# A change to a kernel

A Trainium2 kernel in raw Bass. Each change is traced through the code before it is run; then its result is given, and at the end why.

## The inputs

From the reference program:

~~~python
kernel_name = 'mk_gnn_resnorm_d2_gnn_r8_3ee653'
~~~

The reference program's inputs, by name, type and shape:

~~~text
x: float32 [6250, 64]
src: int32 [200000]
dst: int32 [200000]
edge_type_32: int32 [200000]
edge_weight: float32 [200000]
L0_gnn_weight: float32 [4, 64, 64]
L0_gnn_w_comp: float32 [32, 4]
L0_gnn_bias: float32 [64]
L1_gnn_W: float32 [64, 64]
L1_gnn_b: float32 [64]
~~~

## The kernel

This version passes the check below. Parts that the changes do not touch are left out, as marked.

~~~python
import concourse.bass as bass
from concourse import mybir
from contextlib import ExitStack
N = 6250
E = 200000
D = 64
R = 32
B = 4
P = 128
CH = 8
U = 3
WIN = 44
CHUNKS = -(-E // P)
ITERS = CHUNKS // (CH * U)
TAIL = CHUNKS - ITERS * CH * U
GROUPS = ITERS * U + 1
BLOCKS = -(-CHUNKS // P)
LEFT = CHUNKS - (BLOCKS - 1) * P
TURN = 4
TURNS = -(-BLOCKS // TURN)
STEPS = (ITERS + 1) * U
TILES = -(-N // P)
WB = 107
DEG_WIN = 2 * P
NPAD = TILES * P + max(WIN, WB)
BATCH = 7
BATCHES = TILES // BATCH
HALF = B // 2
EXTRA = -(-N // WIN)
DENSE = U * CH
QUAD = 4
QUADS = CH // QUAD
QUARTERS = U * QUADS
DENSE_CHUNKS = ITERS * DENSE
SPREAD = 7
LANE = P // QUAD
LEAST = 91
BLK = TILES * WB
# ... lines 39 to 44 left out
TURNED_AT = (11, 20, 29, 39, 48, 57)
# ... lines 46 to 53 left out
OPEN = (8, 18, 27, 36, 46, 55)
# ... lines 55 to 58 left out
BANKS = 4
# ... lines 60 to 73 left out
        last = max([e for e in QUOTA if TURNED_AT[e] + 2 <= i], default=0)
# ... lines 75 to 82 left out
    rest = []
# ... lines 84 to 88 left out
UNITS = [unit for step in range(ITERS * U) for unit in VISITS[step]] + LEFT_OVER + REST
BEGUN = [sum(len(VISITS[m]) for m in range(n)) for n in range(ITERS * U + 1)]
# ... lines 91 to 115 left out
LAST = N - (TILES - 1) * P
def gnn_two_layers(nc, x, src, dst, etype, eweight, w0, w_comp, bias0, w1, bias1, out):
    f32 = mybir.dt.float32
    i32 = mybir.dt.int32
# ... lines 120 to 123 left out
    AX = mybir.AxisListType
    table = nc.dram_tensor("x1_table", (TILES * P, D), f32, kind="Internal").ap()
# ... lines 126 to 128 left out
    SRC, DST, TYPE, WEIGHT = range(4)
    COLUMN = {SRC: 0, DST: 1, WEIGHT: 2}
    ctx = ExitStack()
    with ctx:
# ... lines 133 to 136 left out
        def sem(name):
            return ctx.enter_context(nc.semaphore(name))
        ident = sb("ident", [P, P])
        ones = sb("ones", [P, P + 1])
# ... lines 141 to 149 left out
        worst = sb("worst", [P, 2])
        last_offsets = sb("last_offsets", [1, ITERS])
        edges = sb("edges", [P, 3, CHUNKS])
        sources, dests, weights = (edges[:, COLUMN[a], :] for a in (SRC, DST, WEIGHT))
# ... lines 154 to 170 left out
        deg_iota = ones[:, 1:P + 1].bitcast(f16)
# ... lines 172 to 193 left out
        dst_by_group = setup_words(2 * P * CH).bitcast(i32).rearrange("p (h e) -> p h e", h=2)
        key_iota_f = setup_words(2 * KEYS).rearrange("p (v t) -> p v t", t=2)
        key_pairs = setup_words(KEYS).bitcast(f16).rearrange("p (v t) -> p v t", t=2)
        diag = setup_words(4 * P).rearrange("p (d e) -> p d e", d=4)
# ... lines 198 to 204 left out
        first_lanes = setup_words(2 * CH * LANE).rearrange("p (h c l) -> p h c l", h=2, l=LANE)
        first_nodes = setup_words(2 * CH * SPREAD).rearrange("p (h c w) -> p h c w", h=2, w=SPREAD)
# ... lines 207 to 216 left out
        base = first_room[0:1, key_words_at[3] + CHUNKS:key_words_at[3] + CHUNKS + GROUPS]
# ... lines 218 to 220 left out
        not_early = sb("not_early", [1, 1])
        early_flag = sb("early_flag", [1, 1], i32)
        bounds = sb("bounds", [1, 5])
        zero = sb("zero", [P, 1])
# ... lines 225 to 232 left out
        x_nodes = sb("x_nodes", [P, TILES, D])
        room = sb("room", [P, 2 * BLK])
        edge_rows = room[:, 0:3 * BLOCKS * P].rearrange("p (a t e) -> p a t e", a=3, t=BLOCKS)
        blocks_out = room[:, :].rearrange("p (b h w) -> p b h w", b=2, h=TILES)
        h_nodes = room[:, 0:TILES * D].rearrange("p (t f) -> p t f", f=D)
        partials = sb("partials", [P, 2, WB])
        acc_room = sb("acc_room", [P, HALF * NPAD])
        acc0 = acc_room[:, 0:HALF * NPAD].rearrange("p (b n) -> p b n", b=HALF)
# ... lines 241 to 266 left out
        std = sb("std", [P, BATCH])
# ... lines 268 to 272 left out
        turn_ps = [types_ps, coefs_ps]
# ... lines 274 to 285 left out
        node_ps = pb("node_ps", [P, 512])
# ... lines 287 to 289 left out
        window_ps, parts_ps = sums_ps[0], sums_ps[1]
        y_ps = [window_ps, parts_ps]
        deg_keys_ps = sums_ps[2]
        x_loaded = sem("x_loaded")
        params_loaded = sem("params_loaded")
        dst_loaded = sem("dst_loaded")
        consts_ready = sem("consts_ready")
        pool_step = sem("pool_step")
        params_zeroed = sem("params_zeroed")
        diag_ready = sem("diag_ready")
        bases_spread = sem("bases_spread")
        passes_ready = sem("passes_ready")
        start_step = sem("start_step")
        bases_read = sem("bases_read")
        base_ready = sem("base_ready")
        base_again = sem("base_again")
        rows_loaded = {a: sem(f"rows_loaded{a}") for a in (SRC, DST, WEIGHT)}
        rows_are_float = {a: sem(f"rows_are_float{a}") for a in (SRC, DST)}
        types_loaded = [sem(f"types_loaded{r}") for r in range(2)]
        type_step = sem("type_step")
# ... lines 310 to 315 stand in the diff
        idx_ready = sem("idx_ready")
        gathers_begun = sem("gathers_begun")
        counts_reset = sem("counts_reset")
# ... lines 319 to 342 left out
        early_step = sem("early_step")
        early_ready = sem("early_ready")
# ... lines 345 to 351 left out
        firsts_ready = sem("firsts_ready")
        row_counted = sem("row_counted")
        rows_known = sem("rows_known")
        keys_spread = sem("keys_spread")
        window_keys_ready = sem("window_keys_ready")
# ... lines 357 to 390 left out
        deg_iota_ready = sem("deg_iota_ready")
        degs_summed = sem("degs_summed")
        degs_taken = sem("degs_taken")
        y_stored = sem("y_stored")
# ... lines 395 to 409 left out
        START_ITERS = [(i0, min(i0 + 512 // DENSE, ITERS)) for i0 in range(0, ITERS, 512 // DENSE)]
        START_BANKS = [dense_ps[0][:, :], node_ps[:, :], parts_ps[:, :], window_ps[:, 400:512]]
        def slot_is_free(step):
            return step + FREE - (U - 1)
        def load_passes(engine):
            engine.wait_ge(passes_ready, 1)
            return engine.value_load(n_passes[0:1, 0:1], min_val=1, max_val=EXTRA + 1)
        def load_early(engine):
            engine.wait_ge(early_ready, 1)
            return engine.value_load(early_flag[0:1, 0:1], min_val=0, max_val=1)
        def turned_before(h):
# ... lines 421 to 439 stand in the diff
                load_rows(sp, a)
            sp.wait_ge(params_zeroed, 2)
            for j in range(4):
                sp.dma_start(wc_blocks[R * j:R * j + R, j, 0:B], w_comp[:, :]).then_inc(params_loaded, 16)
            for h in range(2):
                sp.dma_start(w0_sb[D * h:D * h + D, :, :], w0[HALF * h:HALF * h + HALF].rearrange("b i o -> i b o")).then_inc(params_loaded, 16)
            sp.dma_start(w1_deg[0:D, 0:D], w1[:, :]).then_inc(params_loaded, 16)
            for h in range(2):
                sp.dma_start(w1_twice[D * h:D * h + D, :], w1[:, :]).then_inc(params_loaded, 16)
# ... lines 449 to 455 stand in the diff
            passes = load_passes(sp)
            early = load_early(sp)
            whole_types = etype[0:ITERS * U * CH * P].rearrange("(i q c e) -> i q c e", q=QUARTERS, c=4, e=P)
            last_types = etype[ITERS * U * CH * P:CHUNKS * P].rearrange("(c e) -> c e", e=P)
# ... lines 460 to 469 left out
            def store_block(b, h):
                done = tiles_done(h)
                sp.wait_ge(chunk_copied, b * DENSE + DENSE + FREE_BANKS)
                sp.dma_start(block_table[bass.ds(b * P, P), done * WB:BLK],
                             blocks_out[:, h % 2, done:TILES, :].rearrange("p h w -> p (h w)")).then_inc(blocks_stored[h % 2], 16)
# ... lines 475 to 492 left out
            with sp.If(early == 1):
# ... lines 494 to 510 left out
                at = BEGUN[-1] + n_early_slots
# ... lines 512 to 516 left out
            with sp.If(early == 0):
                with sp.Fori(0, passes) as k:
                    for i in range(2):
                        load_types(k, i, i)
                    with sp.Fori(0, ITERS // 2 - 1) as m:
                        for r in range(2):
                            load_types(k, m * 2 + (r + 2), r)
                    load_types(k, ITERS - 1, 0)
                    load_last_types(k, 1)
                sp.sem_inc(room_free, 1)
# ... lines 527 to 534 stand in the diff
            nc.gpsimd.memset(ident[:, :], 0.0).then_inc(pool_step, 1)
            pool.wait_ge(pool_step, 2)
            nc.gpsimd.affine_select(out=ident[:, :], in_=ident[:, :], compare_op=ALU.not_equal, fill=1.0, base=0,
                                    pattern=[[-1, P]], channel_multiplier=1).then_inc(consts_ready, 1)
            nc.gpsimd.iota(node_of_deg[:, :], pattern=[[0, 1]], base=0, channel_multiplier=1,
                           allow_small_or_imprecise_dtypes=True).then_inc(row_counted, 1)
            nc.gpsimd.iota(window_row[:, :, :], pattern=[[0, B], [1, WIN]], base=1, channel_multiplier=0,
                           allow_small_or_imprecise_dtypes=True).then_inc(row_counted, 1)
            nc.gpsimd.iota(places[:, 0, 0, :, :], pattern=[[SPREAD, B], [0, WIN]], base=0, channel_multiplier=0,
                           allow_small_or_imprecise_dtypes=True).then_inc(row_counted, 1)
            nc.gpsimd.iota(type_steps, pattern=[[0, 4], [1, R]], base=0, channel_multiplier=0,
                           allow_small_or_imprecise_dtypes=True).then_inc(consts_ready, 1)
            nc.gpsimd.iota(win_iota_sb[:, :], pattern=[[1, WIN]], base=0, channel_multiplier=0,
                           allow_small_or_imprecise_dtypes=True).then_inc(consts_ready, 1)
            nc.gpsimd.iota(win_steps, pattern=[[WIN, EXTRA]], base=WIN, channel_multiplier=0,
                           allow_small_or_imprecise_dtypes=True).then_inc(consts_ready, 1)
# ... lines 551 to 561 stand in the diff
                for j in range(chunks):
# ... lines 563 to 568 stand in the diff
                pool.sem_inc(gathers_begun, 1)
                pool.inc_swdge_sem(rows_gathered, PER_PASS, mode="sub")
# ... lines 571 to 583 stand in the diff
            with pool.Fori(0, passes) as k:
                gather_all(0, k)
            early = load_early(pool)
            def preset(b):
                ts = tiles_of(b)
                pool.wait_ge(x1_normed, b + 1)
                nc.gpsimd.tensor_tensor(h_nodes[:, ts, :], x_nodes[:, ts, :], bias1_bc[:, :].unsqueeze(1).to_broadcast([P, BATCH, D]),
# ... lines 591 to 610 left out
        def _(act):
            load_rows(act, SRC)
            edge = P * CH
            act.dma_start(next_first[:, 0, :], dst[edge:edge + P * edge].rearrange("(g e) -> g e", e=edge)[:, 0:4]).then_inc(nexts_loaded, 16)
            last = GROUPS - 2 - P
            act.dma_start(next_first[0:last, 1, :],
                          dst[(P + 1) * edge:(P + 1 + last) * edge].rearrange("(g e) -> g e", e=edge)[:, 0:4]).then_inc(nexts_loaded, 16)
            act.dma_start(next_first[last:last + 1, 1, 0:1],
# ... lines 619 to 640 stand in the diff
                act.wait_ge(rows_read, step + 1 + FREE)
                act.wait_ge(group_summed, step - 1 + FREE)
                nc.scalar.copy(parts[:, q, :, :], parts_ps[:, 0:QUADS * D].rearrange("p (k f) -> p k f", f=D)).then_inc(part_copied, count)
            def take_root(layer, b):
                act.wait_ge(var_ready, layer * BATCHES + b + 1)
                nc.scalar.activation(std[:, :], var_eps[:, :], ACT.Sqrt).then_inc(std_ready, 1)
# ... lines 647 to 650 left out
            def store_x1(b):
                act.wait_ge(x1_normed, b + 1)
                act.dma_start(table[b * BATCH * P:(b + 1) * BATCH * P, :].rearrange("(t p) f -> p t f", p=P),
                              x_nodes[:, tiles_of(b), :]).then_inc(x1_stored, 16)
            def clear_upper(b):
                act.wait_ge(nodes_out, b + 1)
                cols = slice(b * BATCH * P, (b + 1) * BATCH * P)
                nc.scalar.copy(acc1[D:P, cols], zero[D:P, 0:1].to_broadcast([P - D, BATCH * P])).then_inc(upper_cleared, 1)
            def copy_self(b, part, bank):
                t0, t1 = ((0, 4), (4, BATCH))[part]
# ... lines 661 to 692 left out
            with act.If(early == 1):
                def index(i, s):
                    index_group(rows_read, i * U + s, i * U + s, s, CH, 1)
# ... lines 696 to 709 left out
                for i in range(FIRST_REGULAR, ITERS):
                    turned = TURNED_AT.index(i - 1) if i - 1 in TURNED_AT else None
# ... lines 712 to 750 left out
            with act.If(early == 0):
# ... lines 752 to 765 left out
                with act.Fori(0, passes) as k:
                    step0 = (k + passes) * STEPS
# ... lines 768 to 777 left out
        def _(pe):
            pe.sem_inc(group_summed, FREE)
            pe.sem_inc(rows_read, FREE)
# ... lines 781 to 838 stand in the diff
            early = load_early(pe)
            def look_up_coefs(step, s, chunks, count):
                pe.wait_ge(types_hot, step + 1 + FREE_TYPES)
# ... lines 842 to 913 left out
            def transform(layer, b, bank):
                for t in range(BATCH):
                    cols = slice((b * BATCH + t) * P, (b * BATCH + t + 1) * P)
                    if layer == 0:
                        to = bank[:, t * D:(t + 1) * D]
# ... lines 919 to 923 left out
            def turn_x1(b, part, bank):
                t0, t1 = ((0, 4), (4, BATCH))[part]
# ... lines 926 to 972 left out
            with pe.If(early == 1):
# ... lines 974 to 992 left out
                for i in range(FIRST_REGULAR, ITERS):
                    turns = TURNED_AT.index(i) if i in TURNED_AT else None
                    turned = TURNED_AT.index(i - 1) if i - 1 in TURNED_AT else None
# ... lines 996 to 1054 left out
                bank = dense_ps[len(UNITS) % BANKS]
# ... lines 1056 to 1063 left out
            with pe.If(early == 0):
# ... lines 1065 to 1073 left out
                pe.wait_ge(window_added, passes * STEPS + FREE)
# ... lines 1075 to 1083 left out
                with pe.Fori(0, passes) as k:
# ... lines 1085 to 1087 left out
                    with pe.Fori(0, ITERS) as i:
# ... lines 1089 to 1091 left out
                pe.wait_ge(window_added, passes * 2 * STEPS + FREE)
                for b in range(BATCHES):
                    if b:
                        pe.wait_ge(nodes_read, BATCHES + b)
# ... lines 1096 to 1102 stand in the diff
            dve.wait_ge(params_zeroed, 1)
            for j in range(4):
                nc.vector.memset(wc_blocks[R * j:R * j + R, j, B:B + 1], 1.0)
            nc.vector.memset(deg_columns[:, :], 1.0)
            nc.vector.memset(deg_of_groups[:, :], 0.0)
            nc.vector.memset(zero[:, :], 0.0)
            nc.vector.memset(w1_deg[0:D, D:D + 1], 0.0)
            nc.vector.memset(w1_deg[D:D + 1, 0:D], 0.0)
            nc.vector.memset(w1_deg[D:D + 1, D:D + 1], 1.0).then_inc(params_zeroed, 1)
# ... lines 1112 to 1140 left out
            known_step(nc.vector.scalar_tensor_tensor(node_of_row[:, :], basis_of_row[:, :], -float(LANE), node_of_deg[:, :], ALU.mult, ALU.add))
            whole_parts(basis_of_row[:, :], node_of_row[:, :], SPREAD)
            known_step(nc.vector.scalar_tensor_tensor(node_of_row[:, :], basis_of_row[:, :], -float(SPREAD), node_of_row[:, :], ALU.mult, ALU.add))
            known_step(nc.vector.tensor_scalar(basis_of_row[:, :], basis_of_row[:, :], float(SPREAD), None, ALU.mult))
            row_of = places[:, 0, 0, :, :]
            known_step(nc.vector.tensor_scalar(row_of, row_of, basis_of_row[:, 0:1], None, ALU.is_equal))
            known_step(nc.vector.tensor_tensor(window_row[:, :, :], window_row[:, :, :], row_of, ALU.mult))
            known_step(nc.vector.tensor_scalar(window_row[:, :, :], window_row[:, :, :], -1.0, None, ALU.add))
# ... lines 1149 to 1155 stand in the diff
                nc.vector.tensor_reduce(lo_of[0:n, h, :], of_chunks, AX.X, ALU.min)
                nc.vector.tensor_reduce(hi_of[0:n, h, :], of_chunks, AX.X, ALU.max)
                nc.vector.tensor_copy(first_of[0:n, h, :], of_chunks[:, :, 0]).then_inc(start_step, 1)
            dve.wait_ge(start_step, 3)
            for h in range(2):
                n = P if h == 0 else GROUPS - P
                nc.vector.tensor_reduce(lo[0:n, h:h + 1], lo_of[0:n, h, :], AX.X, ALU.min)
                nc.vector.tensor_reduce(hi[0:n, h:h + 1], hi_of[0:n, h, :], AX.X, ALU.max).then_inc(start_step, 1)
            dve.wait_ge(start_step, 5)
            nc.vector.tensor_tensor(span[:, :], hi[:, :], lo[:, :], ALU.subtract).then_inc(start_step, 1)
            dve.wait_ge(start_step, 6)
            dve.wait_ge(consts_ready, 6)
            for h in range(2):
                nc.vector.tensor_scalar(diag[:, h, :], ident[:, :], lo[:, h:h + 1], None, ALU.mult).then_inc(diag_ready, 1)
                nc.vector.tensor_scalar(diag[:, 2 + h, :], ident[:, :], span[:, h:h + 1], None, ALU.mult).then_inc(diag_ready, 1)
            nc.vector.tensor_copy(first_lanes, first_of[:, :, :].unsqueeze(3).to_broadcast([P, 2, CH, LANE])).then_inc(firsts_ready, 1)
            nc.vector.tensor_copy(first_nodes, first_of[:, :, :].unsqueeze(3).to_broadcast([P, 2, CH, SPREAD])).then_inc(firsts_ready, 1)
# ... lines 1173 to 1210 left out
            whole = GROUPS - 1
# ... lines 1212 to 1219 left out
            nc.vector.tensor_scalar(deg_keys[0:rows, whole:GROUPS], deg_keys_ps[0:rows, whole:GROUPS], node_of_deg[0:rows, 0:1], None,
                                    ALU.add).then_inc(window_keys_ready, 1)
            for b, at in enumerate(TURNED_AT):
                last = nc.vector.tensor_reduce(least_behind[:, b:b + 1], first_base[0:1, (at - 1) * U + 1:GROUPS], AX.X, ALU.min)
            last.then_inc(early_step, 1)
            dve.wait_ge(early_step, 1)
            for b in range(BATCHES - 1):
                nc.vector.tensor_scalar(reached[:, b:b + 1], least_behind[:, b:b + 1], float((b + 1) * BATCH * P), None, ALU.is_lt)
                at = (OPEN[b] - 1) * U
                last = nc.vector.tensor_scalar(reached[:, BATCHES - 1 + b:BATCHES + b], first_base[0:1, at:at + 1],
                                               float((b + 1) * BATCH * P - WB), None, ALU.is_gt)
            last.then_inc(early_step, 1)
            dve.wait_ge(early_step, 2)
            nc.vector.tensor_reduce(not_early[:, :], reached[:, :], AX.X, ALU.add).then_inc(early_step, 1)
            dve.wait_ge(early_step, 3)
# ... lines 1235 to 1270 stand in the diff
            nc.vector.tensor_tensor(wc_rest, wc_blocks[:, :, :], wc_part[0][:, :, :], ALU.subtract).then_inc(wc_step, 1)
            dve.wait_ge(wc_step, 1)
            nc.vector.tensor_copy(wc_part[1][:, :, :], wc_rest).then_inc(wc_ready, 1)
# ... lines 1274 to 1280 stand in the diff
            early = load_early(dve)
            def take_locals():
                nc.vector.tensor_tensor(tail_local[:, :], dests[:, DENSE_CHUNKS:CHUNKS], first_base[:, GROUPS - 1:GROUPS].to_broadcast([P, TAIL]),
                                        ALU.subtract).then_inc(windows_known, 1)
                nc.vector.tensor_copy(base_int[:, :], first_base[0:1, :]).then_inc(windows_known, 1)
                for n, (bank, (i0, i1)) in enumerate(zip(START_BANKS, START_ITERS)):
                    cols = slice(i0 * DENSE, i1 * DENSE)
                    dve.wait_ge(starts_spread, n + 1)
                    nc.vector.tensor_tensor(dests[:, cols], dests[:, cols], bank[:, 0:(i1 - i0) * DENSE], ALU.subtract).then_inc(chunks_local, 1)
                dve.wait_ge(windows_known, 2)
                dve.wait_ge(starts_spread, len(START_ITERS) + 1)
                nc.vector.tensor_tensor(dests[:, DENSE_CHUNKS:CHUNKS], dests[:, DENSE_CHUNKS:CHUNKS], window_ps[:, 508:508 + TAIL],
                                        ALU.subtract).then_inc(chunks_local, 1)
                dve.wait_ge(chunks_local, len(START_ITERS) + 1)
            def take_starts():
                dve.wait_ge(starts_copied, 1)
                nc.vector.tensor_tensor(start_room, starts[0:1, :, :], starts[0:1, :, 0:1].to_broadcast([1, ITERS, DENSE]),
                                        ALU.subtract).then_inc(starts_ready, 1)
                dve.wait_ge(starts_ready, 1)
                nc.vector.tensor_scalar(offsets[:, :, :], start_room, 0.0, float(WB - SPREAD), ALU.max, ALU.min).then_inc(offsets_ready, 1)
            def make_keys(piece):
# ... lines 1302 to 1306 left out
                hi, rest, to_next = key_room[0][:, 0:n, :], key_room[1][:, 0:n, :], key_room[2][:, 0:n, 0:DENSE - 1]
                done = piece * KEY_STEPS
                at = [0]
                def step(instruction):
                    at[0] += 1
                    instruction.then_inc(key_step, 1)
                    dve.wait_ge(key_step, done + at[0])
# ... lines 1314 to 1432 left out
            def first_windows(done):
                whole = (GROUPS - 1) * CH
# ... lines 1435 to 1470 left out
            def end_norm(layer, b):
# ... lines 1472 to 1475 left out
                dve.wait_ge(var_ready, layer * BATCHES + b + 1)
                dve.wait_ge(std_ready, layer * BATCHES + b + 1)
# ... lines 1478 to 1480 left out
                step(nc.vector.scalar_tensor_tensor(rstd[:, :], newton, 1.5, rstd[:, :], ALU.add, ALU.mult), 10)
                if b < BATCHES - 1:
                    step(nc.vector.scalar_tensor_tensor(neg_mean_rstd[:, :], mean[:, :], -1.0, rstd[:, :], ALU.mult, ALU.mult), 11)
                    dve.sem_inc(norm_ready, 1)
                else:
                    step(nc.vector.tensor_tensor(nodes[:, ts, :], nodes[:, ts, :], mean[:, :].unsqueeze(2).to_broadcast([P, BATCH, D]),
                                                 ALU.subtract), 11)
                    nc.vector.tensor_tensor(nodes[:, ts, :], nodes[:, ts, :], rstd[:, :].unsqueeze(2).to_broadcast([P, BATCH, D]),
# ... lines 1489 to 1495 stand in the diff
                ts = tiles_of(b)
                above = acc0[:, 1, b * BATCH * P:b * BATCH * P + BATCH * D].rearrange("p (t f) -> p t f", f=D)
                dve.wait_ge(nodes_out, b + 1)
                nc.vector.tensor_tensor(above, bank[:, 0:BATCH * D].rearrange("p (t f) -> p t f", t=BATCH),
# ... lines 1500 to 1502 left out
                nc.vector.tensor_tensor(x_nodes[:, ts, :], x_nodes[:, ts, :], above, ALU.add).then_inc(x1_step, 1)
                dve.wait_ge(x1_step, 2 * b + 2)
                take_stats(0, b)
            def invert_degs(to, degs, scratch, done):
                nc.vector.tensor_scalar(scratch, degs, 0.0, None, ALU.is_gt)
                nc.vector.tensor_scalar(to, degs, TINY, None, ALU.max).then_inc(deg_step, 1)
                dve.wait_ge(deg_step, done + 1)
                nc.vector.reciprocal(to, to).then_inc(deg_step, 1)
                dve.wait_ge(deg_step, done + 2)
                nc.vector.tensor_tensor(to, to, scratch, ALU.mult).then_inc(deg_step, 1)
                dve.wait_ge(deg_step, done + 3)
            def take_y(b, rows):
                ts = tiles_of(b)
                dve.wait_ge(nodes_out, BATCHES + b + 1)
                nc.vector.tensor_tensor(y_room, rows, inv_deg[:, tiles_of(b)].unsqueeze(2).to_broadcast([P, BATCH, D]), ALU.mult).then_inc(nodes_read, 1)
# ... lines 1518 to 1522 left out
            with dve.If(early == 1):
# ... lines 1524 to 1548 left out
                def find_tiles():
# ... lines 1550 to 1556 left out
                    rows, whole = CH * SPREAD, ITERS * U
# ... lines 1558 to 1753 left out
~~~

## The check

Each version is built for the chip and then run in the instruction-level simulator with its race detector on. The run must end, and the outputs must be finite and agree with the reference within bounds. A version can fail by a data race, a semaphore race, a deadlock, NaN or inf, wrong values, a read of memory that it has not written, or a refusal by the build. The simulator fills memory that was never written with NaN and refuses most reads of bytes that still belong to an earlier tile.

## Change 1, to the kernel above

~~~diff
--- before.py
+++ after.py
@@ -310,6 +310,7 @@
         wc_step = sem("wc_step")
         wc_ready = sem("wc_ready")
         sources_ready = sem("sources_ready")
+        weights_ready = sem("weights_ready")
         acc_zeroed = sem("acc_zeroed")
         rows_turned = sem("rows_turned")
         edges_ready = sem("edges_ready")
@@ -421,19 +422,25 @@
             return sum(at < h for at in TURNED_AT)
         def tiles_of(b):
             return slice(b * BATCH, (b + 1) * BATCH)
+        def even(n):
+            return [(0, n - n % 16), (n - n % 16, n)]
         def load_rows(queue, a):
             to = edge_rows[:, COLUMN[a], :, :] if a == WEIGHT else edge_rows[:, COLUMN[a], :, :].bitcast(i32)
             rows = edge_arrays[a].rearrange("(c e) -> c e", e=P)
             whole = (BLOCKS - 1) * P
-            queue.dma_start(to[:, 0:BLOCKS - 1, :], rows[0:whole, :].rearrange("(t p) e -> p t e", p=P)).then_inc(rows_loaded[a], 16)
+            cuts = (0, TURN, BLOCKS - 1) if a == SRC else (0, BLOCKS - 1)
+            for t0, t1 in zip(cuts, cuts[1:]):
+                queue.dma_start(to[:, t0:t1, :], rows[t0 * P:t1 * P, :].rearrange("(t p) e -> p t e", p=P)).then_inc(rows_loaded[a], 16)
             queue.wait_ge(room_zeroed, 1)
-            queue.dma_start(to[0:LEFT, BLOCKS - 1, :], rows[whole:CHUNKS, :]).then_inc(rows_loaded[a], 16)
+            for p0, p1 in even(LEFT):
+                queue.dma_start(to[p0:p1, BLOCKS - 1, :], rows[whole + p0:whole + p1, :]).then_inc(rows_loaded[a], 16)
         @block.sync
         def _(sp):
             sp.dma_start(dst_by_group[:, 0, :], dst[0:P * P * CH].rearrange("(g e) -> g e", g=P)).then_inc(dst_loaded, 16)
             rest = GROUPS - 1 - P
-            sp.dma_start(dst_by_group[0:rest, 1, :],
-                         dst[P * P * CH:(GROUPS - 1) * P * CH].rearrange("(g e) -> g e", g=rest)).then_inc(dst_loaded, 16)
+            of_rest = dst[P * P * CH:(GROUPS - 1) * P * CH].rearrange("(g e) -> g e", g=rest)
+            for p0, p1 in even(rest):
+                sp.dma_start(dst_by_group[p0:p1, 1, :], of_rest[p0:p1, :]).then_inc(dst_loaded, 16)
             sp.dma_start(dst_by_group[rest:rest + 1, 1, :],
                          dst[(CHUNKS - CH) * P:CHUNKS * P].rearrange("(g e) -> g e", g=1)).then_inc(dst_loaded, 16)
             for a in (DST, WEIGHT):
@@ -449,7 +456,8 @@
             sp.dma_start(bias0_bc[:, :], bias0.rearrange("(a o) -> a o", a=1).to_broadcast([P, D])).then_inc(params_loaded, 16)
             sp.dma_start(bias1_bc[:, :], bias1.rearrange("(a o) -> a o", a=1).to_broadcast([P, D])).then_inc(params_loaded, 16)
             sp.dma_start(x_nodes[:, 0:TILES - 1, :], x[0:(TILES - 1) * P, :].rearrange("(t p) f -> p t f", p=P)).then_inc(x_loaded, 16)
-            sp.dma_start(x_nodes[0:LAST, TILES - 1, :], x[(TILES - 1) * P:N, :]).then_inc(x_loaded, 16)
+            for p0, p1 in even(LAST):
+                sp.dma_start(x_nodes[p0:p1, TILES - 1, :], x[(TILES - 1) * P + p0:(TILES - 1) * P + p1, :]).then_inc(x_loaded, 16)
             for r in range(2):
                 sp.sem_inc(blocks_stored[r], 16)
                 sp.sem_inc(partials_stored[r], 16 * FIRST_PARTIAL[r])
@@ -527,8 +535,9 @@
             sp.wait_ge(y_normed, BATCHES)
             sp.dma_start(out[(BATCHES - 1) * BATCH * P:(TILES - 1) * P, :].rearrange("(t p) f -> p t f", p=P),
                          h_nodes[:, (BATCHES - 1) * BATCH:TILES - 1, :]).then_inc(y_stored, 16)
-            sp.dma_start(out[(TILES - 1) * P:N, :], h_nodes[0:LAST, TILES - 1, :]).then_inc(y_stored, 16)
-            sp.wait_ge(y_stored, 16 * (BATCHES + 1))
+            for p0, p1 in even(LAST):
+                sp.dma_start(out[(TILES - 1) * P + p0:(TILES - 1) * P + p1, :], h_nodes[p0:p1, TILES - 1, :]).then_inc(y_stored, 16)
+            sp.wait_ge(y_stored, 16 * (BATCHES + 2))
         @block.gpsimd
         def _(pool):
             nc.gpsimd.memset(ones[:, 0:P], 1.0).then_inc(pool_step, 1)
@@ -551,11 +560,6 @@
             nc.gpsimd.memset(gathered_rows[:, :, :, D:D + 1], 1.0).then_inc(consts_ready, 1)
             nc.gpsimd.iota(key_iota_f, pattern=[[1, KEYS], [0, 2]], base=0, channel_multiplier=0,
                            allow_small_or_imprecise_dtypes=True).then_inc(consts_ready, 1)
-            nc.gpsimd.memset(acc0[:, :, :], 0.0).then_inc(acc_zeroed, 1)
-            pool.wait_ge(bases_spread, 1)
-            nc.gpsimd.iota(deg_iota, pattern=[[1, DEG_WIN]], base=0, channel_multiplier=0,
-                           allow_small_or_imprecise_dtypes=True).then_inc(deg_iota_ready, 1)
-            passes = load_passes(pool)
             def gather_group(step, s, chunks, rows):
                 pool.wait_ge(idx_ready, step + 1)
                 pool.sem_inc(gathers_begun, 1)
@@ -563,6 +567,12 @@
                     pool.indirect_dma_start(gathered_rows[:, s, j, 0:D], None, rows,
                                             bass.IndirectOffsetOnAxis(ap=idx[:, s, j:j + 1], axis=0)
                                             ).then_inc(rows_gathered[s], 16)
+            for s in range(U):
+                gather_group(s, s, CH, x[:, :])
+            pool.wait_ge(bases_spread, 1)
+            nc.gpsimd.iota(deg_iota, pattern=[[1, DEG_WIN]], base=0, channel_multiplier=0,
+                           allow_small_or_imprecise_dtypes=True).then_inc(deg_iota_ready, 1)
+            passes = load_passes(pool)
             pool.sem_inc(counts_reset, 1)
             def reset_counts(kk):
                 pool.wait_ge(group_summed, kk * STEPS + FREE)
@@ -571,13 +581,17 @@
                 pool.drain().then_inc(counts_reset, 1)
             def gather_all(layer, k):
                 step0 = (k + passes if layer else k) * STEPS
+                rows = table[:, :] if layer else x[:, :]
                 if layer:
                     reset_counts(k + passes)
+                    for s in range(U):
+                        gather_group(step0 + s, s, CH, rows)
                 else:
                     with pool.If(k > 0):
                         reset_counts(k)
-                rows = table[:, :] if layer else x[:, :]
-                with pool.Fori(0, ITERS) as i:
+                        for s in range(U):
+                            gather_group(step0 + s, s, CH, rows)
+                with pool.Fori(1, ITERS) as i:
                     for s in range(U):
                         gather_group(step0 + i * U + s, s, CH, rows)
                 gather_group(step0 + ITERS * U, 0, TAIL, rows)
@@ -619,22 +633,40 @@
                           dst[(GROUPS - 1) * edge:(GROUPS - 1) * edge + 1].rearrange("(g e) -> g e", e=1)).then_inc(nexts_loaded, 16)
             act.dma_start(next_first[last + 1:last + 2, 1, 0:1],
                           dst[CHUNKS * P - 1:CHUNKS * P].rearrange("(g e) -> g e", e=1)).then_inc(nexts_loaded, 16)
-            act.wait_ge(params_zeroed, 2)
-            nc.scalar.activation(std[:, 0:1], zero[:, :], ACT.Sqrt)
-            act.wait_ge(rows_loaded[SRC], 32)
             rows = edge_rows[:, SRC, :, :]
-            nc.scalar.copy(rows[:, 0:BLOCKS - 1, :], rows[:, 0:BLOCKS - 1, :].bitcast(i32)).then_inc(rows_are_float[SRC], 1)
-            nc.scalar.copy(rows[0:LEFT, BLOCKS - 1, :], rows[0:LEFT, BLOCKS - 1, :].bitcast(i32)).then_inc(rows_are_float[SRC], 1)
-            for m, t in enumerate(range(0, BLOCKS, TURN)):
+            def take_sources(m):
+                t = m * TURN
                 n = min(TURN * P, CHUNKS - t * P)
                 act.wait_ge(rows_turned, m + 1)
                 nc.scalar.copy(sources[:, t * P:t * P + n], turn_ps[m % 2][:, 0:n]).then_inc(sources_ready, 1)
-            act.wait_ge(sources_ready, TURNS)
             def index_group(done, step, g, s, chunks, count):
                 act.wait_ge(done, slot_is_free(step))
                 nc.scalar.copy(idx[:, s, 0:chunks], sources[:, bass.ds(g * CH, chunks)]).then_inc(idx_ready, count)
+            act.wait_ge(rows_loaded[SRC], 16)
+            nc.scalar.copy(rows[:, 0:TURN, :], rows[:, 0:TURN, :].bitcast(i32)).then_inc(rows_are_float[SRC], 1)
+            take_sources(0)
+            act.wait_ge(sources_ready, 1)
             for s in range(U):
                 index_group(rows_read, s, s, s, CH, 1)
+            act.wait_ge(rows_loaded[SRC], 64)
+            nc.scalar.copy(rows[:, TURN:BLOCKS - 1, :], rows[:, TURN:BLOCKS - 1, :].bitcast(i32)).then_inc(rows_are_float[SRC], 1)
+            nc.scalar.copy(rows[0:LEFT, BLOCKS - 1, :], rows[0:LEFT, BLOCKS - 1, :].bitcast(i32)).then_inc(rows_are_float[SRC], 1)
+            act.wait_ge(rows_loaded[DST], 48)
+            rows = edge_rows[:, COLUMN[DST], :, :]
+            nc.scalar.copy(rows[:, 0:BLOCKS - 1, :], rows[:, 0:BLOCKS - 1, :].bitcast(i32)).then_inc(rows_are_float[DST], 1)
+            nc.scalar.copy(rows[0:LEFT, BLOCKS - 1, :], rows[0:LEFT, BLOCKS - 1, :].bitcast(i32)).then_inc(rows_are_float[DST], 1)
+            for m in range(1, TURNS):
+                take_sources(m)
+            act.wait_ge(sources_ready, TURNS)
+            act.wait_ge(params_zeroed, 2)
+            nc.scalar.activation(std[:, 0:1], zero[:, :], ACT.Sqrt)
+            for h in range(HALF):
+                last = nc.scalar.copy(acc0[:, h, :], zero[:, 0:1].to_broadcast([P, NPAD]))
+            last.then_inc(acc_zeroed, 1)
+            for m, t in enumerate(range(0, BLOCKS, TURN)):
+                n = min(TURN * P, CHUNKS - t * P)
+                act.wait_ge(rows_turned, 2 * TURNS + m + 1)
+                nc.scalar.copy(weights[:, t * P:t * P + n], turn_ps[m % 2][:, 0:n]).then_inc(weights_ready, 1)
             passes = load_passes(act)
             early = load_early(act)
             def copy_part(step, q, count):
@@ -781,58 +813,60 @@
             pe.sem_inc(dense_summed, FREE_HOTS)
             pe.sem_inc(block_applied, FIRST_APPLIED)
             pe.wait_ge(consts_ready, 6)
-            turned = 0
-            for a in (SRC, DST, WEIGHT):
-                if a == WEIGHT:
-                    pe.wait_ge(rows_loaded[a], 32)
-                else:
-                    pe.wait_ge(rows_are_float[a], 2)
-                for t0 in range(0, BLOCKS, TURN):
-                    if a == SRC and turned >= 2:
-                        pe.wait_ge(sources_ready, turned - 1)
-                    elif turned > TURNS + 1:
-                        pe.wait_ge(edges_ready, turned - TURNS - 1)
-                    for t in range(t0, min(t0 + TURN, BLOCKS)):
-                        n = min(P, CHUNKS - t * P)
-                        last = nc.tensor.transpose(turn_ps[turned % 2][:, (t - t0) * P:(t - t0) * P + n],
-                                                   edge_rows[0:n, COLUMN[a], t, :], ident[0:n, 0:n])
+            def turn_rows(a, banks):
+                for m in banks:
+                    n = (SRC, DST, WEIGHT).index(a) * TURNS + m
+                    if n >= 2 * TURNS + 2:
+                        pe.wait_ge(weights_ready, n - 2 * TURNS - 1)
+                    elif n >= TURNS + 2:
+                        pe.wait_ge(edges_ready, n - TURNS - 1)
+                    elif n >= 2:
+                        pe.wait_ge(sources_ready, n - 1)
+                    for t in range(m * TURN, min(m * TURN + TURN, BLOCKS)):
+                        rows = min(P, CHUNKS - t * P)
+                        at = t % TURN * P
+                        last = nc.tensor.transpose(turn_ps[n % 2][:, at:at + rows], edge_rows[0:rows, COLUMN[a], t, :], ident[0:rows, 0:rows])
                     last.then_inc(rows_turned, 1)
-                    turned += 1
-                if a == SRC:
-                    pe.wait_ge(diag_ready, 4)
-                    for h in range(2):
-                        n = P if h == 0 else GROUPS - P
-                        nc.tensor.matmul(node_ps[:, P * h:P * h + n], ones[:, 0:P], diag[:, h, 0:n], start=True, stop=True)
-                        last = nc.tensor.matmul(node_ps[:, 256 + P * h:256 + P * h + n], ones[:, 0:P], diag[:, 2 + h, 0:n],
-                                                start=True, stop=True)
-                    pe.wait_ge(firsts_ready, 3)
-                    for h in range(2):
-                        last = nc.tensor.matmul(node_ps[:, 452:453], ones[:, 0:P], worst[:, h:h + 1], start=(h == 0), stop=(h == 1))
-                    last.then_inc(bases_spread, 1)
-                    for h in range(2):
-                        n = P if h == 0 else GROUPS - 1 - P
-                        at = P * h
-                        for k in range(QUADS):
-                            firsts = first_lanes[0:n, h, QUAD * k:QUAD * k + QUAD, :].rearrange("p c l -> p (c l)")
-                            nc.tensor.matmul(window_ps[:, k * GROUPS + at:k * GROUPS + at + n], firsts, ident[0:n, 0:n], start=True, stop=True)
-                        firsts = first_nodes[0:n, h, :, :].rearrange("p c w -> p (c w)")
-                        nc.tensor.matmul(deg_keys_ps[0:CH * SPREAD, at:at + n], firsts, ident[0:n, 0:n], start=True, stop=True)
-                    n, at = GROUPS - P, GROUPS - 1
-                    nc.tensor.matmul(window_ps[0:TAIL * LANE, at:at + 1], first_lanes[0:n, 1, CH - TAIL:CH, :].rearrange("p c l -> p (c l)"),
-                                     ident[0:n, n - 1:n], start=True, stop=True)
-                    nc.tensor.matmul(deg_keys_ps[0:TAIL * SPREAD, at:at + 1], first_nodes[0:n, 1, CH - TAIL:CH, :].rearrange("p c w -> p (c w)"),
-                                     ident[0:n, n - 1:n], start=True, stop=True).then_inc(keys_spread, 1)
-                    pe.wait_ge(sources_ready, TURNS)
-                if a == DST:
-                    pe.wait_ge(edges_ready, TURNS)
-                    pe.wait_ge(bases_read, 1)
-                    pe.wait_ge(window_keys_ready, 1)
-                    for bank, (i0, i1) in zip(START_BANKS, START_ITERS):
-                        nc.tensor.matmul(bank[:, 0:(i1 - i0) * DENSE], ident[:, 0:1].to_broadcast([P, P]),
-                                         dests[:, i0 * DENSE:i1 * DENSE], start=True, stop=True).then_inc(starts_spread, 1)
-                    nc.tensor.matmul(window_ps[:, 508:508 + TAIL], ident[:, 0:1].to_broadcast([P, P]),
-                                     dests[:, DENSE_CHUNKS:CHUNKS], start=True, stop=True).then_inc(starts_spread, 1)
-            pe.wait_ge(edges_ready, 2 * TURNS)
+            pe.wait_ge(rows_are_float[SRC], 1)
+            turn_rows(SRC, range(1))
+            pe.wait_ge(diag_ready, 4)
+            for h in range(2):
+                n = P if h == 0 else GROUPS - P
+                nc.tensor.matmul(node_ps[:, P * h:P * h + n], ones[:, 0:P], diag[:, h, 0:n], start=True, stop=True)
+                last = nc.tensor.matmul(node_ps[:, 256 + P * h:256 + P * h + n], ones[:, 0:P], diag[:, 2 + h, 0:n],
+                                        start=True, stop=True)
+            pe.wait_ge(firsts_ready, 3)
+            for h in range(2):
+                last = nc.tensor.matmul(node_ps[:, 452:453], ones[:, 0:P], worst[:, h:h + 1], start=(h == 0), stop=(h == 1))
+            last.then_inc(bases_spread, 1)
+            for h in range(2):
+                n = P if h == 0 else GROUPS - 1 - P
+                at = P * h
+                for k in range(QUADS):
+                    firsts = first_lanes[0:n, h, QUAD * k:QUAD * k + QUAD, :].rearrange("p c l -> p (c l)")
+                    nc.tensor.matmul(window_ps[:, k * GROUPS + at:k * GROUPS + at + n], firsts, ident[0:n, 0:n], start=True, stop=True)
+                firsts = first_nodes[0:n, h, :, :].rearrange("p c w -> p (c w)")
+                nc.tensor.matmul(deg_keys_ps[0:CH * SPREAD, at:at + n], firsts, ident[0:n, 0:n], start=True, stop=True)
+            n, at = GROUPS - P, GROUPS - 1
+            nc.tensor.matmul(window_ps[0:TAIL * LANE, at:at + 1], first_lanes[0:n, 1, CH - TAIL:CH, :].rearrange("p c l -> p (c l)"),
+                             ident[0:n, n - 1:n], start=True, stop=True)
+            nc.tensor.matmul(deg_keys_ps[0:TAIL * SPREAD, at:at + 1], first_nodes[0:n, 1, CH - TAIL:CH, :].rearrange("p c w -> p (c w)"),
+                             ident[0:n, n - 1:n], start=True, stop=True).then_inc(keys_spread, 1)
+            pe.wait_ge(rows_are_float[SRC], 3)
+            turn_rows(SRC, range(1, TURNS))
+            pe.wait_ge(rows_are_float[DST], 2)
+            turn_rows(DST, range(TURNS))
+            pe.wait_ge(rows_loaded[WEIGHT], 48)
+            turn_rows(WEIGHT, range(TURNS))
+            pe.wait_ge(edges_ready, TURNS)
+            pe.wait_ge(bases_read, 1)
+            pe.wait_ge(window_keys_ready, 1)
+            for bank, (i0, i1) in zip(START_BANKS, START_ITERS):
+                nc.tensor.matmul(bank[:, 0:(i1 - i0) * DENSE], ident[:, 0:1].to_broadcast([P, P]),
+                                 dests[:, i0 * DENSE:i1 * DENSE], start=True, stop=True).then_inc(starts_spread, 1)
+            nc.tensor.matmul(window_ps[:, 508:508 + TAIL], ident[:, 0:1].to_broadcast([P, P]),
+                             dests[:, DENSE_CHUNKS:CHUNKS], start=True, stop=True).then_inc(starts_spread, 1)
+            pe.wait_ge(weights_ready, TURNS)
             pe.wait_ge(wc_ready, 3)
             pe.wait_ge(params_loaded, 16 * N_PARAMS)
             passes = load_passes(pe)
@@ -1096,7 +1130,6 @@
                     transform(1, b, sums_ps[0])
         @block.vector
         def _(dve):
-            nc.vector.memset(room[:, 3 * BLOCKS * P:2 * BLK], 0.0)
             nc.vector.memset(edge_rows[:, :, BLOCKS - 1, :], 0.0).then_inc(room_zeroed, 1)
             nc.vector.memset(x_nodes[:, TILES - 1, :], 0.0)
             nc.vector.memset(wc_blocks[:, :, :], 0.0).then_inc(params_zeroed, 1)
@@ -1149,7 +1182,8 @@
             known_step(nc.vector.tensor_copy(span[:, 0:1], node_of_deg[:, :]))
             whole_parts(span[:, 1:2], node_of_deg[:, :], SPREAD)
             known_step(nc.vector.scalar_tensor_tensor(node_of_deg[:, :], span[:, 1:2], -float(SPREAD), span[:, 0:1], ALU.mult, ALU.add))
-            dve.wait_ge(dst_loaded, 48)
+            nc.vector.memset(room[:, 3 * BLOCKS * P:2 * BLK], 0.0)
+            dve.wait_ge(dst_loaded, 64)
             for h in range(2):
                 n = P if h == 0 else GROUPS - P
                 of_chunks = dst_by_group[0:n, h, :].rearrange("p (c e) -> p c e", e=P)
@@ -1235,36 +1269,27 @@
             nc.vector.tensor_tensor(not_early[:, :], not_early[:, :], n_further[0:1, :], ALU.add).then_inc(early_step, 1)
             dve.wait_ge(early_step, 4)
             nc.vector.tensor_tensor(not_early[:, :], not_early[:, :], bounds[:, 4:5], ALU.add).then_inc(early_step, 1)
-            for a in (DST,):
-                dve.wait_ge(rows_loaded[a], 32)
-                rows = edge_rows[:, COLUMN[a], :, :]
-                nc.vector.tensor_copy(rows[:, 0:BLOCKS - 1, :], rows[:, 0:BLOCKS - 1, :].bitcast(i32)).then_inc(rows_are_float[a], 1)
-                nc.vector.tensor_copy(rows[0:LEFT, BLOCKS - 1, :], rows[0:LEFT, BLOCKS - 1, :].bitcast(i32)).then_inc(rows_are_float[a], 1)
-            turned = TURNS
-            for a in (DST, WEIGHT):
-                for t in range(0, BLOCKS, TURN):
-                    n = min(TURN * P, CHUNKS - t * P)
-                    dve.wait_ge(rows_turned, turned + 1)
-                    nc.vector.tensor_copy(edges[:, COLUMN[a], t * P:t * P + n], turn_ps[turned % 2][:, 0:n]).then_inc(edges_ready, 1)
-                    turned += 1
-                if a == DST:
-                    dve.wait_ge(edges_ready, TURNS)
-                    of_iters = dests[0:1, 0:DENSE_CHUNKS].rearrange("p (i c) -> p i c", c=DENSE)
-                    nc.vector.tensor_tensor(last_offsets[:, :], of_iters[:, :, DENSE - 1], of_iters[:, :, 0], ALU.subtract).then_inc(early_step, 1)
-                    dve.wait_ge(early_step, 6)
-                    nc.vector.tensor_reduce(bounds[:, 0:1], last_offsets[:, :], AX.X, ALU.max)
-                    nc.vector.tensor_reduce(bounds[:, 1:2], last_offsets[:, :], AX.X, ALU.min).then_inc(early_step, 1)
-                    dve.wait_ge(early_step, 7)
-                    nc.vector.tensor_scalar(bounds[:, 2:3], bounds[:, 0:1], float(WB - SPREAD), None, ALU.is_gt)
-                    nc.vector.tensor_scalar(bounds[:, 3:4], bounds[:, 1:2], float(LEAST - SPREAD), None, ALU.is_lt).then_inc(early_step, 1)
-                    dve.wait_ge(early_step, 8)
-                    nc.vector.tensor_tensor(bounds[:, 2:3], bounds[:, 2:3], bounds[:, 3:4], ALU.add).then_inc(early_step, 1)
-                    dve.wait_ge(early_step, 9)
-                    nc.vector.tensor_tensor(not_early[:, :], not_early[:, :], bounds[:, 2:3], ALU.add).then_inc(early_step, 1)
-                    dve.wait_ge(early_step, 10)
-                    nc.vector.tensor_scalar(not_early[:, :], not_early[:, :], 0.0, None, ALU.is_gt).then_inc(early_step, 1)
-                    dve.wait_ge(early_step, 11)
-                    nc.vector.tensor_scalar(early_flag[:, :], not_early[:, :], -1.0, 1.0, ALU.mult, ALU.add).then_inc(early_ready, 1)
+            for m, t in enumerate(range(0, BLOCKS, TURN)):
+                n = min(TURN * P, CHUNKS - t * P)
+                dve.wait_ge(rows_turned, TURNS + m + 1)
+                nc.vector.tensor_copy(dests[:, t * P:t * P + n], turn_ps[(TURNS + m) % 2][:, 0:n]).then_inc(edges_ready, 1)
+            dve.wait_ge(edges_ready, TURNS)
+            of_iters = dests[0:1, 0:DENSE_CHUNKS].rearrange("p (i c) -> p i c", c=DENSE)
+            nc.vector.tensor_tensor(last_offsets[:, :], of_iters[:, :, DENSE - 1], of_iters[:, :, 0], ALU.subtract).then_inc(early_step, 1)
+            dve.wait_ge(early_step, 6)
+            nc.vector.tensor_reduce(bounds[:, 0:1], last_offsets[:, :], AX.X, ALU.max)
+            nc.vector.tensor_reduce(bounds[:, 1:2], last_offsets[:, :], AX.X, ALU.min).then_inc(early_step, 1)
+            dve.wait_ge(early_step, 7)
+            nc.vector.tensor_scalar(bounds[:, 2:3], bounds[:, 0:1], float(WB - SPREAD), None, ALU.is_gt)
+            nc.vector.tensor_scalar(bounds[:, 3:4], bounds[:, 1:2], float(LEAST - SPREAD), None, ALU.is_lt).then_inc(early_step, 1)
+            dve.wait_ge(early_step, 8)
+            nc.vector.tensor_tensor(bounds[:, 2:3], bounds[:, 2:3], bounds[:, 3:4], ALU.add).then_inc(early_step, 1)
+            dve.wait_ge(early_step, 9)
+            nc.vector.tensor_tensor(not_early[:, :], not_early[:, :], bounds[:, 2:3], ALU.add).then_inc(early_step, 1)
+            dve.wait_ge(early_step, 10)
+            nc.vector.tensor_scalar(not_early[:, :], not_early[:, :], 0.0, None, ALU.is_gt).then_inc(early_step, 1)
+            dve.wait_ge(early_step, 11)
+            nc.vector.tensor_scalar(early_flag[:, :], not_early[:, :], -1.0, 1.0, ALU.mult, ALU.add).then_inc(early_ready, 1)
             dve.wait_ge(params_loaded, 16 * N_PARAMS)
             nc.vector.tensor_copy(wc_part[0][:, :, :], wc_blocks[:, :, :]).then_inc(wc_ready, 1)
             dve.wait_ge(wc_ready, 1)
@@ -1274,7 +1299,7 @@
             dve.wait_ge(wc_ready, 2)
             nc.vector.tensor_tensor(wc_part[2][:, :, :], wc_rest, wc_part[1][:, :, :], ALU.subtract).then_inc(wc_ready, 1)
             nc.vector.tensor_scalar(neg_bias0[:, :], bias0_bc[:, :], -1.0, None, ALU.mult).then_inc(bias_ready, 1)
-            dve.wait_ge(edges_ready, 2 * TURNS)
+            dve.wait_ge(weights_ready, TURNS)
             dve.wait_ge(bias_ready, 1)
             dve.wait_ge(acc_zeroed, 1)
             passes = load_passes(dve)
@@ -1489,7 +1514,7 @@
                                             ALU.mult).then_inc(normed[layer], 1)
             def add_bias(b):
                 ts = tiles_of(b)
-                dve.wait_ge(x_loaded, 32)
+                dve.wait_ge(x_loaded, 48)
                 nc.vector.tensor_tensor(x_nodes[:, ts, :], x_nodes[:, ts, :], bias0_bc[:, :].unsqueeze(1).to_broadcast([P, BATCH, D]),
                                         ALU.add).then_inc(x1_step, 1)
             def take_x1(b, bank):
~~~

### Trace

**1. The diff, hunk by hunk.**
- Semaphore `weights_ready` is added.
- `even(n)` is added. `load_rows` splits SRC at (0, TURN, BLOCKS-1), and every last block into two DMAs. The second dst load is split too.
- The last x tile load is split in two.
- The last out store is split in two, and `y_stored` goes to BATCHES + 2.
- GpSimd loses the acc0 memset. Three gathers move ahead of `bases_spread`, deg_iota and `load_passes`.
- `gather_all` starts its loop at 1 and puts the first U groups under `k > 0`, or unconditionally for layer 1.
- ScalarE converts SRC in two parts, converts DST, zeroes acc0 and copies the weights from PSUM.
- TensorE uses `turn_rows`, and the start matmuls come after WEIGHT.
- VectorE moves the room memset, waits `dst_loaded` 64, loses the DST conversion and the weight copies, and waits `weights_ready` and `x_loaded` 48.

**2. Constants.** CHUNKS = 1563, ITERS = 65, TAIL = 3, GROUPS = 196, BLOCKS = 13, LEFT = 27, TURNS = 4, TILES = 49, LAST = 106, BATCHES = 7. `even(27)` gives (0,16),(16,27). With rest = 67 it gives (0,64),(64,67). With 106 it gives (0,96),(96,106). No piece is empty.

**3. Do the DMA totals agree?**
- SRC: cuts (0,4,12) give 2 DMAs, plus 2, so 64. ScalarE's second wait is 64.
- DST and WEIGHT: 1 + 2, so 48. ScalarE waits 48 for DST and TensorE waits 48 for WEIGHT.
- dst_loaded: 1 + 2 + 1 = 4 DMAs, 64. The wait is 64.
- x_loaded: 1 + 2, 48. The wait is 48.
- y_stored: the new wait is one DMA more than the old one, for one more DMA. The earlier batch stores are left out.

All totals agree.

**4. The partial wait on SRC.** ScalarE's queue runs `load_rows(act, SRC)`:
- D0: `to[:, 0:4, :]`, rows_loaded[SRC] += 16.
- D1: `to[:, 4:12, :]`, the same semaphore += 16, with no wait after D0.
- `queue.wait_ge(room_zeroed, 1)`, which needs only VectorE's first memset.
- D2: `to[0:16, 12, :]`, += 16. D3: `to[16:27, 12, :]`, += 16.
- the `nexts_loaded` DMAs on another semaphore.

Then `act.wait_ge(rows_loaded[SRC], 16)` and the in-place copy of `rows[:, 0:TURN, :]`. Does 16 mean that D0 has landed? Up to four DMAs can be in flight, each adding 16 to the same semaphore, and nothing waits between D0 and D1. The Trainium skill's DMA page says that a DMA's 16 is the sum of separate per-engine completions, that HWDGE completion is not FIFO per issuing engine, and that two in-flight DMAs sharing one semaphore can meet a wait with a mixture of increments.

D3 has 11 partitions. By that page's rule k is the largest divisor up to 16 common to the slowest dims, so 11, and the sequencer writes the other 5 at once with no data landed. Five from D3 and eleven from anywhere already make 16. D0 and D1 both span 128 partitions and use all 16 engines, so on each engine D0's descriptors start first, but engines finish independently: an engine that has finished D1 counts 2 while another is still in D0. The level 16 is therefore not tied to D0.

The old code waited 32, the whole of its two DMAs, where a mixture is harmless. Here 16 of 64 is a prefix. Nothing else orders the copy behind D0: the params_zeroed wait now comes later, and room_zeroed says nothing of D0. The wait can be met by different increments, and behind it a copy reads and writes blocks 0 to 3 that D0 may still be writing.

**5. Do other waits in the change use prefixes?** `rows_loaded[DST]` 48, `rows_loaded[WEIGHT]` 48, `dst_loaded` 64 and `x_loaded` 48 are full totals. The printed code also keeps in-flight streams apart: `types_loaded[r]`, `blocks_stored[h % 2]` and `rows_gathered[s]` are separate per slot. The SRC 16 wait is the exception.

**6. `turn_rows` banks.** With n = 0 to 11, bank n % 2:
- n = 0, 1: no wait.
- n = 2, 3, 4, 5: sources_ready 1, 2, 3, 4.
- n = 6, 7, 8, 9: edges_ready 1, 2, 3, 4.
- n = 10, 11: weights_ready 1, 2.

Each n waits for the copy of n - 2. For example, n = 8 needs DST m = 2, whose count is 3. The consumers wait rows_turned m + 1, TURNS + m + 1 and 2 * TURNS + m + 1, which fits the numbering. The banks are safe.

**7. Is there a cycle?** ScalarE: SRC first part, take_sources(0) (rows_turned 1), three indices, SRC rest, DST conversion, take_sources 1 to 3. TensorE: bank 0, then `diag_ready` 4 and `firsts_ready` 3 from VectorE, then SRC banks 1 to 3. VectorE reaches diag_ready with dst_loaded and consts_ready 6, and neither needs ScalarE. GpSimd's six consts increments all precede its first gather, which waits idx_ready 1 to 3 that ScalarE supplies after bank 0. deg_iota then waits bases_spread. VectorE's edges copies need rows_turned 5, after keys_spread. ScalarE's weights need n = 8, hence edges_ready 3, which VectorE gives without waiting for weights. No cycle among the printed lines.

**8. Gather trip counts.** k = 0: groups 0 to 2 before the loop, then i = 1 to 64 gives steps 3 to 194, then the tail at 195. For k > 0, `reset_counts` precedes the three groups. Layer 1 does likewise. `counts_reset` still gets its first increment, after those gathers; its waiters are in left-out lines. Each step is gathered once.

**9. acc0 and zero.** ScalarE waits `params_zeroed` 2, whose second increment follows the `zero` memset on VectorE. The last of two in-order copies carries acc_zeroed. Source, destination and broadcast are SBUF fp32, legal for ScalarE. The weights copy reads PSUM, which ScalarE may do. VectorE waits weights_ready 4, TensorE also.

**10. Room memset.** It covers words 4992 to 10485, past edge_rows. It now runs before the dst_loaded wait on VectorE. The printed users, blocks_out and its stores, come much later. The left-out aliases cannot be judged.

**11. Start matmuls.** They wait edges_ready 4, bases_read 1 and window_keys_ready 1, before writing node_ps, parts_ps and window_ps. The same waits guard them as before, and turn_ps is apart from those banks. This closes.

**12. Weighing.** Totals, bank rotation, trip counts and engine order hold. The one fault found is `act.wait_ge(rows_loaded[SRC], 16)`, with D0 to D3 able to be in flight on that one semaphore. It is ahead of the other changed computation on ScalarE, and the detector would meet it at the start of the run. As named, it is a wait that different increments can meet, with the data race on blocks 0 to 3 as its consequence. The remaining doubt is whether the detector takes DMAs of one queue as finishing in order. The forecast is a semaphore race.

Verdict before the run: it fails with a semaphore race (chance of passing: 27 in 100).

### Result

The version failed with a semaphore race.

~~~text
SemaphoreRace: Activation (I-2322) waits for semaphore $113 rows_loaded0 >= 16, which can be met by Activation (I-2312) (incremented it to 16) and also by Activation (I-2316) (incremented it to 64): on hardware the wait may pass after either.
~~~

## Trying a fix

Step 4 found this fault. Semaphore $113, rows_loaded0, is rows_loaded[SRC]; the refused wait is ScalarE's wait for 16, which the increments to 16 (I-2312) and to 64 (I-2316) can both meet. The load of blocks 0 to 3 needs its own semaphore.

~~~diff
--- before.py
+++ after.py
@@ -312,4 +312,5 @@
         sources_ready = sem("sources_ready")
         weights_ready = sem("weights_ready")
+        first_rows_loaded = sem("first_rows_loaded")
         acc_zeroed = sem("acc_zeroed")
         rows_turned = sem("rows_turned")
@@ -431,5 +432,6 @@
             cuts = (0, TURN, BLOCKS - 1) if a == SRC else (0, BLOCKS - 1)
             for t0, t1 in zip(cuts, cuts[1:]):
-                queue.dma_start(to[:, t0:t1, :], rows[t0 * P:t1 * P, :].rearrange("(t p) e -> p t e", p=P)).then_inc(rows_loaded[a], 16)
+                loaded = first_rows_loaded if a == SRC and t0 == 0 else rows_loaded[a]
+                queue.dma_start(to[:, t0:t1, :], rows[t0 * P:t1 * P, :].rearrange("(t p) e -> p t e", p=P)).then_inc(loaded, 16)
             queue.wait_ge(room_zeroed, 1)
             for p0, p1 in even(LEFT):
@@ -643,5 +645,5 @@
                 act.wait_ge(done, slot_is_free(step))
                 nc.scalar.copy(idx[:, s, 0:chunks], sources[:, bass.ds(g * CH, chunks)]).then_inc(idx_ready, count)
-            act.wait_ge(rows_loaded[SRC], 16)
+            act.wait_ge(first_rows_loaded, 16)
             nc.scalar.copy(rows[:, 0:TURN, :], rows[:, 0:TURN, :].bitcast(i32)).then_inc(rows_are_float[SRC], 1)
             take_sources(0)
@@ -649,5 +651,5 @@
             for s in range(U):
                 index_group(rows_read, s, s, s, CH, 1)
-            act.wait_ge(rows_loaded[SRC], 64)
+            act.wait_ge(rows_loaded[SRC], 48)
             nc.scalar.copy(rows[:, TURN:BLOCKS - 1, :], rows[:, TURN:BLOCKS - 1, :].bitcast(i32)).then_inc(rows_are_float[SRC], 1)
             nc.scalar.copy(rows[0:LEFT, BLOCKS - 1, :], rows[0:LEFT, BLOCKS - 1, :].bitcast(i32)).then_inc(rows_are_float[SRC], 1)
~~~

The new semaphore receives one DMA's 16, so its wait ties to blocks 0 to 3. The three other SRC loads total 48, the full count of rows_loaded[SRC], and DST and WEIGHT keep 48. One more semaphore is used, likely within the limit. The main risk is a second fault hidden by the first, in the moved acc0 zeroing, room memset or early gathers, whose left-out aliases and waiters cannot be checked. Chance of passing: 73 in 100.

The patched version failed with a data race.

~~~text
PsumBankConflict: PSUM bank conflict (core 0): DVE READ(sums_ps0) and the earlier PE WRITE(sums_ps0) both use PSUM bank 3, partitions 0-31, and nothing orders them: the earlier instruction is PE instruction #58 and engine DVE is only synchronized with PE instructions through #57. Two engines may not access one 2048-byte PSUM bank within the same 32-partition quadrant at the same time, reads included and whether or not their bytes overlap (here partitions 0-127 on PE and 0-127 on DVE): the bank is one single-ported RAM per partition and the hardware does not arbitrate. On trn2 the NEFF runs to completion and NRT reports TRAINIUM_NC_ERROR_TYPE_PSUM_COLLISION (NRT_EXEC_COMPLETED_WITH_ERR, code 1004), a colliding read can return corrupted data and a colliding Activation or DVE write is mostly dropped; measured for every pairing of a PE write, an Activation read or write and a DVE read or write in one block, clean across quadrants and across banks. Order the two with a semaphore wait, or put them on different banks. (neuron-cc's scheduler fences such pairs, in a pass concourse does not ru
~~~

### A second try, on top of the first

The SRC race is gone, and a fault it hid now shows. Recounting PE: 39 transposes, 4 diag and 2 worst matmuls, 8 key matmuls, then four start matmuls end at #57. PE #58 is the last start matmul, into window_ps[:, 508:511], and window_ps is sums_ps0. In take_locals the fourth pass waits starts_spread 4, which covers #57, and reads window_ps from column 400, in the same bank. Before change 1 the WEIGHT transposes followed #58, so VectorE's wait for edges_ready 2 * TURNS covered it. The change moved those transposes ahead of the start matmuls, and weights_ready does not cover #58. VectorE has to wait for all five increments. Beside the weights_ready wait, this restores the old order for every later VectorE instruction, left-out ones included.

~~~diff
--- before.py
+++ after.py
@@ -1303,4 +1303,5 @@
             nc.vector.tensor_scalar(neg_bias0[:, :], bias0_bc[:, :], -1.0, None, ALU.mult).then_inc(bias_ready, 1)
             dve.wait_ge(weights_ready, TURNS)
+            dve.wait_ge(starts_spread, len(START_ITERS) + 1)
             dve.wait_ge(bias_ready, 1)
             dve.wait_ge(acc_zeroed, 1)
~~~

The fifth increment of starts_spread comes from PE #58, so VectorE cannot read window_ps before that write ends. The start matmuls need edges_ready 4 and window_keys_ready, both given earlier by VectorE, and bases_read, which likely comes before as well, so no cycle is expected. Semaphore counts stay the same. What remains is a further order lost by the moved work that only left-out lines would show. Chance of passing: 76 in 100.

The patched version passed the check.

The run confirms that the two mends together pass; the patched version was not run on a chip. The last wait adds more order than the reported fault needs. In the printed `take_locals`, the fourth pass lacked the fifth `starts_spread` increment, the first three passes read other banks, and the tail subtraction already waits for it. Now all VectorE work behind the new wait is ordered after the tail start matmul, as it was before change 1.

## Why change 1 failed

Two rules decide the case. The first is from the Trainium skill's DMA page: a DMA's 16 is a sum of per-engine completions, and DMAs in flight on one semaphore, issued with no wait between them, can mix, so a wait is tied to one of them only if it asks for their full total. The previous kernel's wait of 32 was the total of its two DMAs.

The second is from the skill's PSUM page: two engines may not access one bank within one 32-partition quadrant at once, even at different columns. A wait covers TensorE's work only up to the increment it counts. The previous kernel was protected by order: VectorE's wait for `edges_ready` 8 needed WEIGHT transposes queued behind the tail start matmul.

A chip can be harmed by both. The conversion may read and overwrite blocks still being written, and wrong sources would feed the gathers. A collision in `window_ps` ends with status 1004 and may return wrong starts, which `dests` would keep.

The trace in hindsight. The forecast was right, and step 4 decided it: four DMAs, 4 × 16 = 64, against a wait of 16.

Step 11 is right that TensorE's own waits before the start matmuls are the same as before, but its conclusion, "This closes", is false, because it did not look at the reader. The four WEIGHT transpose groups now come before the start matmuls, so `weights_ready` 4 says nothing of them. The first try's run showed this fault once the semaphore race was gone. Step 12's "The one fault found" therefore left one out, and its statement that engine order holds is false for this read of `window_ps`.

Step 12's doubt is settled for this wait: in judging it, the checker does not take one queue's DMAs as finishing in order. Step 10 left aliases unseen; the patched version's pass shows no fault from them.

To carry over. When one load is split into several DMAs on one semaphore, check whether any wait is below their full total while a DMA that it does not count may already be in flight. If so, give the piece that is consumed early its own semaphore, or issue the other pieces after the wait. When matmuls are moved later, check which reader relied on work that used to follow them.
